# Layer norm, top-2 mixture of experts and causal grouped attention, residual sum

A Trainium2 kernel in raw Bass, and a series of changes to it. Each change is traced through the code, then its result is given.

The kernel loads `x` into `acc`, normalises each token tile, splits it into a high and a low fp16 part, and lets PE transpose both, which ACT copies into `xt`. A gate picks two of eight experts per token; a loop over `e` runs the expert products on PE through four PSUM banks, while DVE and ACT apply bias and relu and add the result to `acc`, and SP streams the next expert into `we32` and slices of the attention weights into `scan`. Attention then runs as a software pipeline of pairs: PE fills scores, transposes, values and projections, ACT does exponentials and all high parts except that of the probabilities, and DVE does masking, that high part, low parts and the sums into `acc`. `pr`, `ps_split` and `pT` have two slots by head parity, and `gen`, `sco`, `tra` and `att` have two PSUM banks each. Order between engines, and between dependent instructions of one engine other than PE's accumulating matmuls, comes from counted semaphores.

## The inputs

The reference program's inputs, by name, type and shape:

~~~text
L0_attn_hidden_states: float32 [4, 512, 512]
L0_attn_w_q: float32 [512, 4096]
L0_attn_w_k: float32 [512, 1024]
L0_attn_w_v: float32 [512, 1024]
L0_attn_w_o: float32 [4096, 512]
L0_ffn_W_gate: float32 [512, 8]
L0_ffn_b_gate: float32 [8]
L0_ffn_W_e: float32 [8, 512, 512]
L0_ffn_b_e: float32 [8, 512]
~~~

## The kernel

This version passes the check below.

~~~python
from contextlib import ExitStack
import concourse.bass as bass
from concourse import mybir
ALU = mybir.AluOpType
ACT = mybir.ActivationFunctionType
AX_X = mybir.AxisListType.X
F32 = mybir.dt.float32
F16 = mybir.dt.float16
I32 = mybir.dt.int32
U32 = mybir.dt.uint32
ABSMAX = bass.bass_isa.ReduceOp.absmax
P = 128
HEAD = 128
EPS = 1e-5
MASKED = -3.0e38
LOWEST = -3.4e38
HI, LO = 0, 1
PARTS = ((HI, HI), (HI, LO), (LO, HI))
def attention_moe(nc, x, w_q, w_k, w_v, w_o, w_gate, b_gate, w_e, b_e, out):
    B, S, D = x.shape
    T = B * S
    NT = T // P
    KT = D // P
    NKV = w_k.shape[1] // HEAD
    NQ = w_q.shape[1] // HEAD
    R = NQ // NKV
    NE = w_gate.shape[1]
    QT = S // P
    NIT = NKV * B
    NH = NIT * R
    assert (P, KT, R, QT, B, NE) == (128, 4, 4, 4, 4, 8)
    SCORE_AT = {3: 0, 2: 512, 0: 896, 1: 1024}
    SCORE_FILLS = ((3,), (2, 0), (1,))
    CAUSAL = P * QT * (QT + 1) // 2
    PT_AT = {0: 0, 1: 512, 3: 896, 2: 1024}
    PT_FILL = 1024
    ctx = ExitStack()
    with ctx:
        def sb(name, shape, dt, where=ctx):
            return where.enter_context(nc.sbuf_tensor(name, shape, dt))
        def pb(name, shape, dt):
            return ctx.enter_context(nc.psum_tensor(name, shape, dt))
        def sem(name):
            return ctx.enter_context(nc.semaphore(name))
        acc = sb("acc", [P, NT, D], F32)
        xt = sb("xt", [P, 2, KT, T], F16)
        wst = sb("wst", [P, 1280], F32)
        wst_q = wst[:, 0:512].rearrange("p (k c) -> p k c", k=KT)
        wst_o = wst[:, 512:1024]
        wst_k = wst[:, 1024:1152]
        wst_v = wst[:, 1152:1280]
        wq = sb("wq", [P, 2 * R, 2, KT, HEAD], F16)
        wk = sb("wk", [P, 2, KT, 2, HEAD], F16)
        wv = sb("wv", [P, 2, KT, 2, HEAD], F16)
        wo = sb("wo", [P, 2 * R, 2, D], F16)
        ident = sb("ident", [P, P], F16)
        causal = sb("causal", [P, S], F32)
        wmax = sb("wmax", [P, 4, NE], F32)
        wmax4 = sb("wmax4", [P, 4], F32)
        wall4 = sb("wall4", [P, 4], F32)
        wpow = sb("wpow", [P, 4], F32)
        winv = sb("winv", [P, 4], F32)
        wscale = sb("wscale", [P, 4], F32)
        score_scale = sb("score_scale", [P, 1], F32)
        neg_score_scale = sb("neg_score_scale", [P, 1], F32)
        out_scale = sb("out_scale", [P, 1], F32)
        tmp1 = sb("tmp1", [P, 2], F32)
        early = ExitStack()
        xn = sb("xn", [P, 2, D], F32, early)
        xs = sb("xs", [P, 2, 2, D], F16, early)
        bn = sb("bn", [P, NT, 6], F32, early)
        mv = sb("mv", [P, NT, 2], F32, early)
        std = sb("std", [P, NT], F32, early)
        rstd = sb("rstd", [P, NT], F32, early)
        eps = sb("eps", [P, 1], F32, early)
        wg32 = sb("wg32", [P, KT, NE], F32, early)
        wg = sb("wg", [P, 2, KT, NE], F16, early)
        bg = sb("bg", [P, NE], F32, early)
        iota8 = sb("iota8", [P, NE], F32, early)
        logits = sb("logits", [P, NT, NE], F32, early)
        top8 = sb("top8", [P, NT, 8], F32, early)
        top8i = sb("top8i", [P, NT, 8], U32, early)
        top2 = sb("top2", [P, NT, 2], F32, early)
        is1 = sb("is1", [P, NT, NE], F32, early)
        is2 = sb("is2", [P, NT, NE], F32, early)
        half = sb("half", [P, NT, NE], F32, early)
        we32 = sb("we32", [P, KT, D], F32, early)
        we = sb("we", [P, 2, 2, KT, D], F16, early)
        be = sb("be", [P, NE, D], F32, early)
        emax = sb("emax", [P, NE + 1], F32, early)
        eall = sb("eall", [P, NE + 1], F32, early)
        epow = sb("epow", [P, NE + 1], F32, early)
        einv = sb("einv", [P, NE + 1], F32, early)
        escale = sb("escale", [P, NE + 1], F32, early)
        eundo = sb("eundo", [P, NE + 1], F32, early)
        pre = sb("pre", [P, 2, D], F32, early)
        act_y = sb("act_y", [P, 2, D], F32, early)
        scan = sb("scan", [P, 5120], F32, early)
        early.close()
        kT = sb("kT", [P, 2, S], F16)
        vs = sb("vs", [P, 2, QT, HEAD], F16)
        qT = sb("qT", [P, 2, 2, S], F16)
        pr = sb("pr", [P, 2, CAUSAL], F32)
        ps_split = sb("ps_split", [P, 2, 2, CAUSAL], F16)
        pT = sb("pT", [P, 2, 2, CAUSAL], F16)
        oT = sb("oT", [P, 2, R, 2, S], F16)
        carrier = sb("carrier", [P, 2, 3], F32)
        rowmax = sb("rowmax", [P, 2, QT], F32)
        negmax = sb("negmax", [P, 2, QT], F32)
        rowsum = sb("rowsum", [P, 2, QT], F32)
        rinv = sb("rinv", [P, 2, QT], F32)
        gen = [pb(f"gen{i}", [P, 512], F32) for i in range(2)]
        sco = [pb(f"sco{i}", [P, 512], F32) for i in range(2)]
        tra = [pb(f"tra{i}", [P, 1024], F16) for i in range(2)]
        att = [pb(f"att{i}", [P, 512], F32) for i in range(2)]
        ring4 = [sco[0], sco[1], att[0], att[1]]
        x_loaded = [sem(f"x_loaded{b}") for b in range(B)]
        gate_loaded = sem("gate_loaded")
        be_loaded = sem("be_loaded")
        we_loaded = sem("we_loaded")
        scan_loaded = sem("scan_loaded")
        w_loaded = sem("w_loaded")
        stored = sem("stored")
        consts = sem("consts")
        dve_chain = sem("dve_chain")
        std_done = sem("std_done")
        stats_done = sem("stats_done")
        xn_done = sem("xn_done")
        xhi_done = sem("xhi_done")
        xlo_done = sem("xlo_done")
        xt_filled = sem("xt_filled")
        xt_done = sem("xt_done")
        emax_done = sem("emax_done")
        eall_done = sem("eall_done")
        escale_done = sem("escale_done")
        wghi_done = sem("wghi_done")
        wg_done = sem("wg_done")
        gate_filled = sem("gate_filled")
        half_done = sem("half_done")
        wehi_done = sem("wehi_done")
        we_done = sem("we_done")
        y_filled = sem("y_filled")
        y_free = sem("y_free")
        relu_done = sem("relu_done")
        y_added = sem("y_added")
        scan_free = sem("scan_free")
        wmax_done = sem("wmax_done")
        wall_done = sem("wall_done")
        wscale_done = sem("wscale_done")
        w_hi = sem("w_hi")
        w_ready = sem("w_ready")
        q_filled, q_hi, q_ready = sem("q_filled"), sem("q_hi"), sem("q_ready")
        k_filled, k_hi, k_ready = sem("k_filled"), sem("k_hi"), sem("k_ready")
        v_filled, v_hi, v_ready = sem("v_filled"), sem("v_hi"), sem("v_ready")
        s_filled = sem("s_filled")
        s_masked = sem("s_masked")
        bias_ready = sem("bias_ready")
        exp_done = sem("exp_done")
        rinv_done = sem("rinv_done")
        p_hi = sem("p_hi")
        p_split = sem("p_split")
        pt_filled, pt_ready = sem("pt_filled"), sem("pt_ready")
        o_filled, o_hi, o_ready = sem("o_filled"), sem("o_hi"), sem("o_ready")
        out_filled, out_added = sem("out_filled"), sem("out_added")
        x_v = x.rearrange("b (t p) d -> b p t d", p=P)
        out_v = out.rearrange("b (t p) d -> b p t d", p=P)
        wq_v = w_q.rearrange("(k p) c -> p k c", p=P)
        wk_v = w_k.rearrange("(k p) c -> p k c", p=P)
        wv_v = w_v.rearrange("(k p) c -> p k c", p=P)
        wo_v = w_o.rearrange("(h p) n -> p h n", p=P)
        scan_v = [(w.rearrange("(p a) n -> p (a n)", p=P), w.shape[0] * w.shape[1] // P // NE)
                  for w in (w_q, w_k, w_v, w_o)]
        SCAN_AT = [sum(n for _, n in scan_v[:i]) for i in range(4)]
        def scanned(i):
            return scan[:, SCAN_AT[i]:SCAN_AT[i] + scan_v[i][1]]
        block = ctx.enter_context(nc.Block())
        @block.sync
        def _(sp):
            for b in range(B):
                sp.dma_start(acc[:, b * QT:(b + 1) * QT, :], x_v[b]).then_inc(x_loaded[b], 16)
                if b == 0:
                    sp.dma_start(wg32[:, :, :], w_gate.rearrange("(k p) e -> p k e", p=P)).then_inc(gate_loaded, 16)
                    sp.dma_start(bg[:, :], b_gate.partition_broadcast(P)).then_inc(gate_loaded, 16)
                    sp.dma_start(we32[:, :, :], w_e[0].rearrange("(k p) n -> p k n", p=P)).then_inc(we_loaded, 16)
            sp.dma_start(be[:, :, :], b_e.partition_broadcast(P)).then_inc(be_loaded, 16)
            with sp.Fori(0, NE) as e:
                sp.wait_ge(we_done, e + 1)
                sp.dma_start(we32[:, :, :],
                             w_e[bass.ds((e + 1) % NE, 1)].rearrange("e (k p) n -> p (e k) n", p=P)
                             ).then_inc(we_loaded, 16)
                sp.wait_ge(scan_free, e + 1)
                for i, (view, n) in enumerate(scan_v):
                    sp.dma_start(scanned(i), view[:, bass.ds(e * n, n)]).then_inc(scan_loaded, 16)
            def load_piece(j, o_too=True):
                h = j % NQ
                sp.dma_start(wst_q, wq_v[:, :, bass.ds(h * HEAD, HEAD)]).then_inc(w_loaded, 16)
                sp.dma_start(wst_k, wk_v[:, bass.ds(h % KT, 1), bass.ds((h // R) * HEAD, HEAD)]).then_inc(w_loaded, 16)
                sp.dma_start(wst_v, wv_v[:, bass.ds(h % KT, 1), bass.ds((h // R) * HEAD, HEAD)]).then_inc(w_loaded, 16)
                sp.dma_start(wst_o, wo_v[:, bass.ds((j + NQ - 2) % NQ, 1), :]).then_inc(w_loaded, 16)
            for j in range(5):
                if j:
                    sp.wait_ge(w_ready, j)
                load_piece(j)
            sp.wait_ge(w_ready, 5)
            load_piece(5)
            with sp.Fori(1, NIT - 1) as it:
                sp.wait_ge(w_ready, it + 5)
                load_piece(it + 5)
            for b in range(B - 1):
                sp.wait_ge(out_added, QT * (NIT - B + b + 1))
                sp.dma_start(out_v[b], acc[:, b * QT:(b + 1) * QT, :]).then_inc(stored, 16)
            for t in range(QT):
                sp.wait_ge(out_added, QT * (NIT - 1) + t + 1)
                sp.dma_start(out_v[B - 1][:, t, :], acc[:, (B - 1) * QT + t, :]).then_inc(stored, 16)
            sp.wait_ge(stored, 16 * (B - 1 + QT))
        @block.gpsimd
        def _(pool):
            pool.memset(ident[:, :], 0.0).then_inc(consts, 1)
            pool.memset(causal[:, :], 0.0).then_inc(consts, 1)
            pool.wait_ge(consts, 2)
            pool.affine_select(out=ident[:, :], in_=ident[:, :], compare_op=ALU.not_equal, fill=1.0, base=0,
                               pattern=[[-1, P]], channel_multiplier=1).then_inc(consts, 1)
            pool.affine_select(out=causal[:, S - P:S], in_=causal[:, S - P:S], compare_op=ALU.is_ge, fill=MASKED,
                               base=0, pattern=[[-1, P]], channel_multiplier=1).then_inc(consts, 1)
            pool.iota(iota8[:, :], pattern=[[1, NE]], base=0, channel_multiplier=0,
                      allow_small_or_imprecise_dtypes=True).then_inc(consts, 1)
            for e in range(NE + 1):
                pool.wait_ge(emax_done, e + 1)
                pool.partition_all_reduce(eall[:, :], emax[:, :], P, ABSMAX).then_inc(eall_done, 1)
            pool.wait_ge(wmax_done, 1)
            pool.partition_all_reduce(wall4[:, :], wmax4[:, :], P, ABSMAX).then_inc(wall_done, 1)
        @block.scalar
        def _(act):
            act.wait_ge(stats_done, 1)
            for b in range(B):
                act.wait_ge(stats_done, b + 2)
                act.activation(std[:, b * QT:(b + 1) * QT], mv[:, b * QT:(b + 1) * QT, 1], ACT.Sqrt,
                               bias=eps[:, 0:1]).then_inc(std_done, 1)
                for t in range(b * QT, (b + 1) * QT):
                    act.wait_ge(xn_done, t + 1)
                    if t >= 2:
                        act.wait_ge(xt_filled, t - 1)
                    act.activation(xs[:, t % 2, HI, :], xn[:, t % 2, :], ACT.Copy).then_inc(xhi_done, 1)
                    act.wait_ge(xt_filled, t + 1)
                    act.activation(xt[:, :, :, t * P:(t + 1) * P],
                                   tra[t % 2][:, :].rearrange("p (s k c) -> p s k c", s=2, k=KT),
                                   ACT.Copy).then_inc(xt_done, 1)
            act.wait_ge(escale_done, 1)
            act.activation(wg[:, HI], wg32[:, :, :], ACT.Copy, scale=escale[:, NE:NE + 1]).then_inc(wghi_done, 1)
            def expert_hi(e):
                act.activation(we[:, bass.ds(e % 2, 1), HI], we32[:, :, :], ACT.Copy,
                               scale=escale[:, bass.ds(e % NE, 1)]).then_inc(wehi_done, 1)
            expert_hi(0)
            act.wait_ge(half_done, 1)
            with act.Fori(0, NE) as e:
                for t in range(NT):
                    act.wait_ge(y_free, NT * e + t + 1 + 4)
                    if t >= 2:
                        act.wait_ge(y_added, NT * e + t - 1)
                    act.activation(act_y[:, t % 2, :], pre[:, t % 2, :], ACT.Relu,
                                   scale=half[:, t, bass.ds(e, 1)]).then_inc(relu_done, 1)
                    if t == 3:
                        act.wait_ge(escale_done, e + 2)
                        expert_hi(e + 1)
            act.wait_ge(wscale_done, 1)
            def weights_hi(j):
                act.wait_ge(w_loaded, 64 * j + 64)
                act.activation(wq[:, bass.ds(j % (2 * R), 1), HI], wst_q, ACT.Copy, scale=wscale[:, 0:1])
                act.activation(wk[:, bass.ds((j // R) % 2, 1), bass.ds(j % KT, 1), HI], wst_k, ACT.Copy,
                               scale=wscale[:, 1:2])
                act.activation(wv[:, bass.ds((j // R) % 2, 1), bass.ds(j % KT, 1), HI], wst_v, ACT.Copy,
                               scale=wscale[:, 2:3])
                act.activation(wo[:, bass.ds((j + 2 * R - 2) % (2 * R), 1), HI], wst_o, ACT.Copy,
                               scale=wscale[:, 3:4]).then_inc(w_hi, 1)
            def q_high(bank, h, slot):
                act.wait_ge(q_filled, h + 1)
                act.activation(qT[:, slot, HI, :], gen[bank][:, :], ACT.Copy).then_inc(q_hi, 1)
            def k_high(bank, it):
                act.wait_ge(k_filled, it + 1)
                act.activation(kT[:, HI, :], gen[bank][:, :], ACT.Copy).then_inc(k_hi, 1)
            def v_high(bank, it):
                act.wait_ge(v_filled, it + 1)
                act.activation(vs[:, HI], gen[bank][:, :].rearrange("p (t d) -> p t d", t=QT),
                               ACT.Copy).then_inc(v_hi, 1)
            def exps(h, slot):
                act.wait_ge(bias_ready, h + 1)
                for i in range(QT):
                    a = SCORE_AT[i]
                    row = pr[:, slot, a:a + P * (i + 1)]
                    last = act.activation(row, row, ACT.Exp, bias=negmax[:, slot, i:i + 1],
                                          scale=score_scale[:, 0:1], accum_out=rowsum[:, slot, i:i + 1])
                last.then_inc(exp_done, 1)
            def pt_copies(h, slot):
                for u in range(3):
                    act.wait_ge(pt_filled, 3 * h + u + 1)
                    bank = tra[(3 * slot + u) % 2]
                    if u < 2:
                        src, dst = bank[:, :], pT[:, slot, u, 0:PT_FILL]
                    else:
                        w = CAUSAL - PT_FILL
                        src, dst = bank[:, 0:2 * w].rearrange("p (s c) -> p s c", s=2), pT[:, slot, :, PT_FILL:CAUSAL]
                    act.activation(dst, src, ACT.Copy).then_inc(pt_ready, 1)
            def o_high(h, it, r):
                act.wait_ge(o_filled, h + 1)
                act.activation(oT[:, bass.ds(it % 2, 1), r, HI, :], att[r % 2][:, :], ACT.Copy).then_inc(o_hi, 1)
            for j in range(5):
                if j:
                    act.wait_ge(w_ready, j)
                weights_hi(j)
            k_high(0, 0)
            for h in range(3):
                q_high((1, 0, 1)[h], h, h % 2)
                if h < 2:
                    exps(h, h)
            def pair(it, first=False, last=False):
                for r in range(R):
                    n = it * R + r
                    if not (last and r >= 1):
                        q_high(Q_BANK[r], n + 3, (r + 1) % 2)
                    pt_copies(n, r % 2)
                    if r == 1 and not last:
                        k_high(1, it + 1)
                    if not (first and r == 0):
                        o_high(n - 1, it if r else it - 1, (r - 1) % R)
                    if r == 0:
                        v_high(1, it)
                    if r == 2 and not last:
                        act.wait_ge(k_filled, it + 2)
                        weights_hi(it + 5)
                    if not (last and r >= 2):
                        exps(n + 2, r % 2)
            pair(0, first=True)
            with act.Fori(1, NIT - 1) as it:
                pair(it)
            pair(NIT - 1, last=True)
            o_high(NH - 1, NIT - 1, R - 1)
        @block.vector
        def _(dve):
            chain = [0]
            def link(ins):
                chain[0] += 1
                ins.then_inc(dve_chain, 1)
                dve.wait_ge(dve_chain, chain[0])
            def powers(allmax, pow2, inv, scale):
                link(dve.tensor_scalar(pow2, allmax, 2.0 ** -60, None, ALU.max))
                link(dve.tensor_scalar(pow2.bitcast(I32), pow2.bitcast(I32), 0x7F800000, None, ALU.bitwise_and))
                link(dve.reciprocal(inv, pow2))
                return dve.tensor_scalar(scale, inv, 8.0, None, ALU.mult)
            dve.memset(eps[:, :], EPS).then_inc(stats_done, 1)
            link(dve.memset(emax[:, :], 0.0))
            dve.memset(tmp1[:, 1:2], 0.0).then_inc(scan_free, 1)
            for b in range(B):
                tiles = range(b * QT, (b + 1) * QT)
                dve.wait_ge(x_loaded[b], 16)
                for t in tiles:
                    ins = dve.bn_stats(bn[:, t, :], acc[:, t, :])
                link(ins)
                for t in tiles:
                    ins = dve.bn_aggr(mv[:, t, :], bn[:, t, :])
                ins.then_inc(stats_done, 1)
                if b == 0:
                    dve.wait_ge(gate_loaded, 32)
                    dve.tensor_reduce(emax[:, NE:NE + 1], wg32[:, :, :], mybir.AxisListType.XY, ALU.max,
                                      apply_absolute_value=True)
                    dve.wait_ge(we_loaded, 16)
                    dve.tensor_reduce(emax[:, 0:1], we32[:, :, :], mybir.AxisListType.XY, ALU.max,
                                      apply_absolute_value=True).then_inc(emax_done, 1)
                dve.wait_ge(std_done, b + 1)
                link(dve.reciprocal(rstd[:, b * QT:(b + 1) * QT], std[:, b * QT:(b + 1) * QT]))
                for t in tiles:
                    if t >= 2:
                        dve.wait_ge(xhi_done, t - 1)
                    dve.tensor_scalar(xn[:, t % 2, :], acc[:, t, :], mv[:, t, 0:1], rstd[:, t:t + 1],
                                      ALU.subtract, ALU.mult).then_inc(xn_done, 1)
                    dve.wait_ge(xhi_done, t + 1)
                    dve.wait_ge(xn_done, t + 1)
                    if t >= 2:
                        dve.wait_ge(xt_filled, t - 1)
                    dve.tensor_tensor(xs[:, t % 2, LO, :], xn[:, t % 2, :], xs[:, t % 2, HI, :],
                                      ALU.subtract).then_inc(xlo_done, 1)
            dve.wait_ge(eall_done, 1)
            link(powers(eall[:, NE:NE + 1], epow[:, NE:NE + 1], einv[:, NE:NE + 1], escale[:, NE:NE + 1]))
            powers(eall[:, 0:1], epow[:, 0:1], einv[:, 0:1], escale[:, 0:1]).then_inc(escale_done, 1)
            link(dve.tensor_scalar(eundo[:, 0:1], epow[:, 0:1], 0.125, None, ALU.mult))
            link(dve.tensor_scalar(eundo[:, NE:NE + 1], epow[:, NE:NE + 1], 0.125, None, ALU.mult))
            dve.wait_ge(escale_done, 1)
            dve.wait_ge(wghi_done, 1)
            dve.scalar_tensor_tensor(out=wg[:, LO], in0=wg32[:, :, :], scalar=escale[:, NE:NE + 1], in1=wg[:, HI],
                                     op0=ALU.mult, op1=ALU.subtract).then_inc(wg_done, 1)
            def expert_lo(e):
                dve.wait_ge(wehi_done, e + 1)
                dve.scalar_tensor_tensor(out=we[:, bass.ds(e % 2, 1), LO].rearrange("p e k n -> p (e k n)"),
                                         in0=we32[:, :, :].rearrange("p k n -> p (k n)"),
                                         scalar=escale[:, bass.ds(e % NE, 1)],
                                         in1=we[:, bass.ds(e % 2, 1), HI].rearrange("p e k n -> p (e k n)"),
                                         op0=ALU.mult, op1=ALU.subtract).then_inc(we_done, 1)
            expert_lo(0)
            dve.wait_ge(gate_filled, 1)
            for t in range(NT):
                ins = dve.scalar_tensor_tensor(out=logits[:, t, :], in0=gen[0][:, t * NE:(t + 1) * NE],
                                               scalar=eundo[:, NE:NE + 1], in1=bg[:, :], op0=ALU.mult, op1=ALU.add)
            link(ins)
            for t in range(NT):
                ins = dve.max(top8[:, t, :], logits[:, t, :])
            link(ins)
            for t in range(NT):
                ins = dve.max_index(top8i[:, t, :], top8[:, t, :], logits[:, t, :])
            link(ins)
            link(dve.tensor_copy(top2[:, :, :], top8i[:, :, 0:2]))
            dve.wait_ge(consts, 5)
            all_iota = iota8[:, :].unsqueeze(1).broadcast_to([P, NT, NE])
            dve.tensor_tensor(is1[:, :, :], all_iota, top2[:, :, 0:1].broadcast_to([P, NT, NE]), ALU.is_equal)
            link(dve.tensor_tensor(is2[:, :, :], all_iota, top2[:, :, 1:2].broadcast_to([P, NT, NE]), ALU.is_equal))
            link(dve.tensor_tensor(is1[:, :, :], is1[:, :, :], is2[:, :, :], ALU.add))
            dve.tensor_scalar(half[:, :, :], is1[:, :, :], 0.5, None, ALU.mult).then_inc(half_done, 1)
            dve.wait_ge(be_loaded, 16)
            dve.memset(tmp1[:, :], 0.0).then_inc(y_free, 4)
            def add_y(e, t):
                dve.wait_ge(relu_done, NT * e + t + 1)
                dve.tensor_tensor(acc[:, t, :], acc[:, t, :], act_y[:, t % 2, :], ALU.add).then_inc(y_added, 1)
            sub = chain[0]
            CH = 4
            with dve.Fori(0, NE) as e:
                step = [0]
                def elink(ins):
                    step[0] += 1
                    ins.then_inc(dve_chain, 1)
                    dve.wait_ge(dve_chain, sub + CH * e + step[0])
                nxt = bass.ds((e + 1) % NE, 1)
                dve.wait_ge(we_loaded, 16 * (e + 2))
                dve.tensor_reduce(emax[:, nxt], we32[:, :, :].rearrange("p k n -> p (k n)"), AX_X, ALU.max,
                                  apply_absolute_value=True).then_inc(emax_done, 1)
                for t in range(NT):
                    dve.wait_ge(y_filled, NT * e + t + 1)
                    if t >= 2:
                        dve.wait_ge(relu_done, NT * e + t - 1)
                    dve.scalar_tensor_tensor(out=pre[:, t % 2, :], in0=ring4[t % 4][:, :],
                                             scalar=eundo[:, bass.ds(e, 1)], in1=be[:, bass.ds(e, 1), :],
                                             op0=ALU.mult, op1=ALU.add).then_inc(y_free, 1)
                    if t >= 1:
                        add_y(e, t - 1)
                    if t == 2:
                        dve.wait_ge(eall_done, e + 2)
                        elink(dve.tensor_scalar(epow[:, nxt], eall[:, nxt], 2.0 ** -60, None, ALU.max))
                        elink(dve.tensor_scalar(epow[:, nxt].bitcast(I32), epow[:, nxt].bitcast(I32), 0x7F800000,
                                                None, ALU.bitwise_and))
                        elink(dve.reciprocal(einv[:, nxt], epow[:, nxt]))
                        elink(dve.tensor_scalar(escale[:, nxt], einv[:, nxt], 8.0, None, ALU.mult))
                        dve.tensor_scalar(eundo[:, nxt], epow[:, nxt], 0.125, None, ALU.mult).then_inc(escale_done, 1)
                    if t == 5:
                        expert_lo(e + 1)
                    if t == 8:
                        dve.wait_ge(scan_loaded, 64 * (e + 1))
                        for i in range(3):
                            dve.tensor_reduce(wmax[:, i, bass.ds(e, 1)], scanned(i), AX_X, ALU.max,
                                              apply_absolute_value=True)
                    if t == 11:
                        dve.tensor_reduce(wmax[:, 3, bass.ds(e, 1)], scanned(3), AX_X, ALU.max,
                                          apply_absolute_value=True).then_inc(scan_free, 1)
                add_y(e, NT - 1)
                assert step[0] == CH
            chain[0] = sub + CH * NE
            dve.wait_ge(scan_free, NE + 1)
            dve.tensor_reduce(wmax4[:, :], wmax[:, :, :], AX_X, ALU.max).then_inc(wmax_done, 1)
            dve.wait_ge(wall_done, 1)
            link(powers(wall4[:, :], wpow[:, :], winv[:, :], wscale[:, :]))
            link(dve.tensor_scalar(tmp1[:, 0:1], wpow[:, 0:1], wpow[:, 1:2], HEAD ** -0.5 / 64, ALU.mult, ALU.mult))
            dve.tensor_copy(score_scale[:, :], tmp1[:, 0:1])
            dve.tensor_scalar(neg_score_scale[:, :], tmp1[:, 0:1], -1.0, None, ALU.mult)
            link(dve.tensor_scalar(out_scale[:, :], wpow[:, 2:3], wpow[:, 3:4], 1.0 / 64, ALU.mult, ALU.mult))
            dve.tensor_copy(tmp1[:, 0:1], out_scale[:, :]).then_inc(wscale_done, 1)
            def weights_lo(j):
                dve.wait_ge(w_hi, j + 1)
                def low(dst, src, high, m):
                    return dve.scalar_tensor_tensor(out=dst, in0=src, scalar=wscale[:, m:m + 1], in1=high,
                                                    op0=ALU.mult, op1=ALU.subtract)
                q = wq[:, bass.ds(j % (2 * R), 1)]
                low(q[:, :, LO].rearrange("p e k c -> p (e k c)"), wst[:, 0:512],
                    q[:, :, HI].rearrange("p e k c -> p (e k c)"), 0)
                for w, src, m in ((wk, wst_k, 1), (wv, wst_v, 2)):
                    a = w[:, bass.ds((j // R) % 2, 1), bass.ds(j % KT, 1)]
                    low(a[:, :, :, LO].rearrange("p a b c -> p (a b c)"), src,
                        a[:, :, :, HI].rearrange("p a b c -> p (a b c)"), m)
                o = wo[:, bass.ds((j + 2 * R - 2) % (2 * R), 1)]
                low(o[:, :, LO].rearrange("p e n -> p (e n)"), wst_o,
                    o[:, :, HI].rearrange("p e n -> p (e n)"), 3).then_inc(w_ready, 1)
            def mask_rows(h, slot):
                if not (isinstance(h, int) and h < 2):
                    dve.wait_ge(p_split, h - 1)
                for u, tiles in enumerate(SCORE_FILLS):
                    dve.wait_ge(s_filled, 3 * h + u + 1)
                    dve.memset(carrier[:, slot, u:u + 1], 0.0)
                    at = 0
                    for i in tiles:
                        w = P * (i + 1)
                        a = SCORE_AT[i]
                        ins = dve.tensor_tensor_reduce(pr[:, slot, a:a + w], sco[(3 * slot + u) % 2][:, at:at + w],
                                                       causal[:, S - w:S], 1.0, LOWEST, ALU.add, ALU.max,
                                                       rowmax[:, slot, i:i + 1])
                        at += w
                    ins.then_inc(s_masked, 1)
                dve.wait_ge(s_masked, 3 * h + 3)
                dve.tensor_scalar(negmax[:, slot, :], rowmax[:, slot, :], neg_score_scale[:, 0:1], None,
                                  ALU.mult).then_inc(bias_ready, 1)
            def split_hi(h, slot):
                dve.wait_ge(exp_done, h + 1)
                dve.reciprocal(rinv[:, slot, :], rowsum[:, slot, :]).then_inc(rinv_done, 1)
                if not (isinstance(h, int) and h < 2):
                    dve.wait_ge(pt_filled, 3 * h - 3)
                dve.wait_ge(rinv_done, h + 1)
                for i in range(QT):
                    a, w = SCORE_AT[i], P * (i + 1)
                    ins = dve.tensor_scalar(ps_split[:, slot, HI, a:a + w], pr[:, slot, a:a + w],
                                            rinv[:, slot, i:i + 1], None, ALU.mult)
                ins.then_inc(p_hi, 1)
            def split_lo(h, slot):
                dve.wait_ge(p_hi, h + 1)
                for i in range(QT):
                    a, w = SCORE_AT[i], P * (i + 1)
                    ins = dve.scalar_tensor_tensor(out=ps_split[:, slot, LO, a:a + w], in0=pr[:, slot, a:a + w],
                                                   scalar=rinv[:, slot, i:i + 1], in1=ps_split[:, slot, HI, a:a + w],
                                                   op0=ALU.mult, op1=ALU.subtract)
                ins.then_inc(p_split, 1)
            def q_low(bank, h, slot):
                dve.wait_ge(q_hi, h + 1)
                dve.tensor_tensor(qT[:, slot, LO, :], gen[bank][:, :], qT[:, slot, HI, :],
                                  ALU.subtract).then_inc(q_ready, 1)
            def k_low(bank, it):
                dve.wait_ge(k_hi, it + 1)
                dve.tensor_tensor(kT[:, LO, :], gen[bank][:, :], kT[:, HI, :], ALU.subtract).then_inc(k_ready, 1)
            def v_low(bank, it):
                dve.wait_ge(v_hi, it + 1)
                dve.tensor_tensor(vs[:, LO].rearrange("p t d -> p (t d)"), gen[bank][:, :],
                                  vs[:, HI].rearrange("p t d -> p (t d)"), ALU.subtract).then_inc(v_ready, 1)
            def o_low(h, it, r):
                dve.wait_ge(o_hi, h + 1)
                o = oT[:, bass.ds(it % 2, 1), r]
                dve.tensor_tensor(o[:, :, LO], att[r % 2][:, :].unsqueeze(1), o[:, :, HI], ALU.subtract).then_inc(o_ready, 1)
            def add_out(bank, it, t):
                dve.wait_ge(out_filled, QT * it + t + 1)
                a = acc[:, bass.ds((it % B) * QT + t, 1), :].rearrange("p e n -> p (e n)")
                dve.scalar_tensor_tensor(out=a, in0=gen[bank][:, :], scalar=out_scale[:, 0:1], in1=a,
                                         op0=ALU.mult, op1=ALU.add).then_inc(out_added, 1)
            for j in range(5):
                weights_lo(j)
            k_low(0, 0)
            for h in range(3):
                q_low((1, 0, 1)[h], h, h % 2)
                if h < 2:
                    mask_rows(h, h)
            split_hi(0, 0)
            split_lo(0, 0)
            def pair(it, first=False, last=False):
                for r in range(R):
                    n = it * R + r
                    if not (last and r >= 2):
                        mask_rows(n + 2, r % 2)
                    more = not (last and r == R - 1)
                    if more:
                        split_hi(n + 1, (r + 1) % 2)
                    if r == 3 and not first:
                        add_out(OUT_BANK[2], it - 1, 2)
                    if not (last and r >= 1):
                        q_low(Q_BANK[r], n + 3, (r + 1) % 2)
                    if more:
                        split_lo(n + 1, (r + 1) % 2)
                    if r == 1 and not last:
                        k_low(1, it + 1)
                    if r == 2 and not first:
                        add_out(OUT_BANK[1], it - 1, 1)
                    if not (first and r == 0):
                        o_low(n - 1, it if r else it - 1, (r - 1) % R)
                    if r == 0:
                        v_low(1, it)
                    if r == 1 and not first:
                        add_out(OUT_BANK[0], it - 1, 0)
                    if r == 3 and not first:
                        add_out(OUT_BANK[3], it - 1, 3)
                    if r == 2 and not last:
                        weights_lo(it + 5)
            pair(0, first=True)
            with dve.Fori(1, NIT - 1) as it:
                pair(it)
            pair(NIT - 1, last=True)
            o_low(NH - 1, NIT - 1, R - 1)
            for t in range(QT):
                add_out(t % 2, NIT - 1, t)
        @block.tensor
        def _(pe):
            def products(dst, pairs):
                n = len(pairs)
                for i, (stat, mov) in enumerate(pairs):
                    for m, (a, b) in enumerate(PARTS):
                        ins = pe.matmul(dst, stat(a), mov(b), start=(i == 0 and m == 0),
                                        stop=(i == n - 1 and m == len(PARTS) - 1))
                return ins
            pe.wait_ge(consts, 5)
            for t in range(NT):
                pe.wait_ge(xhi_done, t + 1)
                pe.wait_ge(xlo_done, t + 1)
                if t >= 2:
                    pe.wait_ge(xt_done, t - 1)
                for s in (HI, LO):
                    for k in range(KT):
                        c = (s * KT + k) * P
                        ins = pe.transpose(tra[t % 2][:, c:c + P], xs[:, t % 2, s, k * P:(k + 1) * P], ident[:, :])
                ins.then_inc(xt_filled, 1)
            pe.wait_ge(wg_done, 1)
            pe.wait_ge(xt_done, NT)
            for t in range(NT):
                for k in range(KT):
                    for a in (HI, LO):
                        for b in (HI, LO):
                            ins = pe.matmul(gen[0][:, t * NE:(t + 1) * NE], xt[:, a, k, t * P:(t + 1) * P], wg[:, b, k, :],
                                            start=(k == 0 and a == HI and b == HI),
                                            stop=(k == KT - 1 and a == LO and b == LO))
            ins.then_inc(gate_filled, 1)
            with pe.Fori(0, NE) as e:
                pe.wait_ge(we_done, e + 1)
                for t in range(NT):
                    pe.wait_ge(y_free, NT * e + t + 1)
                    products(ring4[t % 4][:, :],
                             [(lambda a, k=k: xt[:, a, k, t * P:(t + 1) * P],
                               lambda b, k=k: we[:, bass.ds(e % 2, 1), b, k, :]) for k in range(KT)]).then_inc(y_filled, 1)
            def tokens(part, k, it, lo=0, n=S):
                return xt[:, part, k, bass.ds((it % B) * S + lo, n)]
            def fill_q(bank, h, it, r):
                w = bass.ds(((it // B) % 2) * R + r, 1)
                products(gen[bank][:, :], [(lambda a, k=k: wq[:, w, a, k, :], lambda b, k=k: tokens(b, k, it))
                                           for k in range(KT)]).then_inc(q_filled, 1)
            def fill_k(bank, it):
                w = bass.ds((it // B) % 2, 1)
                products(gen[bank][:, :], [(lambda a, k=k: wk[:, w, k, a, :], lambda b, k=k: tokens(b, k, it))
                                           for k in range(KT)]).then_inc(k_filled, 1)
            def fill_v(bank, it):
                w = bass.ds((it // B) % 2, 1)
                for t in range(QT):
                    ins = products(gen[bank][:, t * HEAD:(t + 1) * HEAD],
                                   [(lambda a, k=k: tokens(a, k, it, t * P, P), lambda b, k=k: wv[:, w, k, b, :])
                                    for k in range(KT)])
                ins.then_inc(v_filled, 1)
            def fill_scores(h, slot):
                pe.wait_ge(q_ready, h + 1)
                for u, tiles in enumerate(SCORE_FILLS):
                    if not (isinstance(h, int) and 3 * h + u < 2):
                        pe.wait_ge(s_masked, 3 * h + u - 1)
                    at = 0
                    for i in tiles:
                        w = P * (i + 1)
                        ins = products(sco[(3 * slot + u) % 2][:, at:at + w],
                                       [(lambda a: qT[:, slot, a, i * P:(i + 1) * P], lambda b: kT[:, b, 0:w])])
                        at += w
                    ins.then_inc(s_filled, 1)
            def transpose_p(h, slot):
                pe.wait_ge(p_split, h + 1)
                for u in range(3):
                    if not (isinstance(h, int) and 3 * h + u < 2):
                        pe.wait_ge(pt_ready, 3 * h + u - 1)
                    for part, j in ((u, 0), (u, 1), (u, 3)) if u < 2 else ((HI, 2), (LO, 2)):
                        for i in range(j, QT):
                            a = SCORE_AT[i] + j * P
                            c = PT_AT[j] % PT_FILL + (i - j) * P + (part * 2 * P if u == 2 else 0)
                            ins = pe.transpose(tra[(3 * slot + u) % 2][:, c:c + P], ps_split[:, slot, part, a:a + P],
                                               ident[:, :])
                    ins.then_inc(pt_filled, 1)
            def fill_o(h, slot):
                pe.wait_ge(pt_ready, 3 * h + 3)
                if not (isinstance(h, int) and h < 2):
                    pe.wait_ge(o_ready, h - 1)
                for j in range(QT):
                    w = S - j * P
                    for m, (a, b) in enumerate(PARTS):
                        ins = pe.matmul(att[slot][:, j * P:S], vs[:, a, j, :], pT[:, slot, b, PT_AT[j]:PT_AT[j] + w],
                                        start=(j == 0 and m == 0), stop=(j == QT - 1 and m == len(PARTS) - 1))
                ins.then_inc(o_filled, 1)
            def fill_out(bank, it, t):
                if t == 0:
                    pe.wait_ge(o_ready, R * it + R)
                w = (it // B) % 2
                products(gen[bank][:, :],
                         [(lambda a, r=r: oT[:, bass.ds(it % 2, 1), r, a, t * P:(t + 1) * P],
                           lambda b, r=r: wo[:, bass.ds(w * R + r, 1), b, :]) for r in range(R)]).then_inc(out_filled, 1)
            pe.wait_ge(y_free, NE * NT + 4)
            pe.wait_ge(w_ready, 5)
            fill_k(0, 0)
            fill_q(1, 0, 0, 0)
            pe.wait_ge(k_ready, 1)
            fill_q(0, 1, 0, 1)
            fill_scores(0, 0)
            fill_q(1, 2, 0, 2)
            fill_scores(1, 1)
            def pair(it, first=False, last=False):
                for r in range(R):
                    n = it * R + r
                    if r == 2 and not last:
                        pe.wait_ge(k_ready, it + 2)
                    if not (last and r >= 2):
                        fill_scores(n + 2, r % 2)
                    if r == 1:
                        pe.wait_ge(w_ready, NIT + 4 if last else it + 5)
                    if r == 3 and not first:
                        if last:
                            pe.wait_ge(v_ready, NIT)
                        else:
                            pe.wait_ge(q_ready, n + 3)
                        fill_out(1, it - 1, 2)
                    if not (last and r >= 1):
                        if r == 0:
                            pe.wait_ge(q_ready, n + 3)
                        elif r == 1:
                            pe.wait_ge(q_ready, n + 3)
                        elif r == 2:
                            pe.wait_ge(k_ready, it + 2)
                        elif first:
                            pe.wait_ge(q_ready, n + 2)
                        else:
                            pe.wait_ge(out_added, QT * (it - 1) + 2)
                        nit = it if r == 0 else it + 1
                        fill_q(Q_BANK[r], n + 3, nit, (r + 3) % R)
                    transpose_p(n, r % 2)
                    if r == 1 and not last:
                        pe.wait_ge(v_ready, it + 1)
                        fill_k(1, it + 1)
                    if r == 2 and not first:
                        pe.wait_ge(out_added, QT * (it - 1) + 1)
                        fill_out(0, it - 1, 1)
                    if not (first and r == 0):
                        if r == 1:
                            pe.wait_ge(v_ready, it + 1)
                        fill_o(n - 1, (r + 1) % 2)
                    if r == 0:
                        if first:
                            pe.wait_ge(q_ready, 3)
                        else:
                            pe.wait_ge(q_ready, n + 4)
                        fill_v(1, it)
                    if r == 1 and not first:
                        pe.wait_ge(q_ready, NH if last else n + 4)
                        fill_out(0, it - 1, 0)
                    if r == 3 and not first:
                        pe.wait_ge(out_added, QT * (it - 1) + 3)
                        fill_out(1, it - 1, 3)
            pair(0, first=True)
            with pe.Fori(1, NIT - 1) as it:
                pair(it)
            pair(NIT - 1, last=True)
            fill_o(NH - 1, 1)
            for t in range(QT):
                pe.wait_ge(out_added, QT * (NIT - 1) + t - 1)
                fill_out(t % 2, NIT - 1, t)
Q_BANK = (0, 0, 1, 0)
OUT_BANK = (0, 0, 1, 1)
_INS = ['L0_attn_hidden_states', 'L0_attn_w_q', 'L0_attn_w_k', 'L0_attn_w_v', 'L0_attn_w_o', 'L0_ffn_W_gate',
        'L0_ffn_b_gate', 'L0_ffn_W_e', 'L0_ffn_b_e']
def kernel(**inputs):
    import numpy as _np
    import concourse.bacc as _bacc
    from concourse import mybir as _mybir
    from concourse.bass_utils import run_bass_kernel_spmd as _run
    nc = _bacc.Bacc("TRN2", target_bir_lowering=False, num_devices=1)
    arrays, args = {}, []
    for name in _INS:
        a = _np.ascontiguousarray(inputs[name])
        arrays[f"in_{name}_dram"] = a
        args.append(nc.dram_tensor(f"in_{name}_dram", a.shape, _mybir.dt.from_np(a.dtype), kind="ExternalInput").ap())
    shape = inputs[_INS[0]].shape
    args.append(nc.dram_tensor("out_0_dram", shape, F32, kind="ExternalOutput").ap())
    attention_moe(nc, *args)
    r = _run(nc, [arrays], core_ids=[0])
    return r.results[0]["out_0_dram"]
~~~

## The check

Each version is built for the chip and then run in the instruction-level simulator with its race detector on. The run must end, and the outputs must be finite and agree with the reference within bounds. A version can fail by a data race (a PSUM bank conflict among them), a semaphore race, a deadlock, NaN or inf, wrong values, a read of memory that it has not written, or a refusal by the build. The simulator fills memory that was never written with NaN and refuses most reads of bytes that still belong to an earlier tile.

## Change 1, to the kernel above

~~~diff
--- before.py
+++ after.py
@@ -143,7 +143,7 @@
         y_free = sem("y_free")
         relu_done = sem("relu_done")
         y_added = sem("y_added")
-        scan_free = sem("scan_free")
+        scan_done = sem("scan_done")
         wmax_done = sem("wmax_done")
         wall_done = sem("wall_done")
         wscale_done = sem("wscale_done")
@@ -188,7 +188,7 @@
                 sp.dma_start(we32[:, :, :],
                              w_e[bass.ds((e + 1) % NE, 1)].rearrange("e (k p) n -> p (e k) n", p=P)
                              ).then_inc(we_loaded, 16)
-                sp.wait_ge(scan_free, e + 1)
+                sp.wait_ge(scan_done, e)
                 for i, (view, n) in enumerate(scan_v):
                     sp.dma_start(scanned(i), view[:, bass.ds(e * n, n)]).then_inc(scan_loaded, 16)
             def load_piece(j, o_too=True):
@@ -348,7 +348,6 @@
                 return dve.tensor_scalar(scale, inv, 8.0, None, ALU.mult)
             dve.memset(eps[:, :], EPS).then_inc(stats_done, 1)
             link(dve.memset(emax[:, :], 0.0))
-            dve.memset(tmp1[:, 1:2], 0.0).then_inc(scan_free, 1)
             for b in range(B):
                 tiles = range(b * QT, (b + 1) * QT)
                 dve.wait_ge(x_loaded[b], 16)
@@ -456,11 +455,11 @@
                                               apply_absolute_value=True)
                     if t == 11:
                         dve.tensor_reduce(wmax[:, 3, bass.ds(e, 1)], scanned(3), AX_X, ALU.max,
-                                          apply_absolute_value=True).then_inc(scan_free, 1)
+                                          apply_absolute_value=True).then_inc(scan_done, 1)
                 add_y(e, NT - 1)
                 assert step[0] == CH
             chain[0] = sub + CH * NE
-            dve.wait_ge(scan_free, NE + 1)
+            dve.wait_ge(scan_done, NE)
             dve.tensor_reduce(wmax4[:, :], wmax[:, :, :], AX_X, ALU.max).then_inc(wmax_done, 1)
             dve.wait_ge(wall_done, 1)
             link(powers(wall4[:, :], wpow[:, :], winv[:, :], wscale[:, :]))
@@ -732,7 +731,7 @@
                         if first:
                             pe.wait_ge(q_ready, 3)
                         else:
-                            pe.wait_ge(q_ready, n + 4)
+                            pe.wait_ge(out_added, QT * (it - 1))
                         fill_v(1, it)
                     if r == 1 and not first:
                         pe.wait_ge(q_ready, NH if last else n + 4)
~~~

The change renames `scan_free` to `scan_done`, drops its initial increment and lowers both waits on it by one, and makes PE wait on `out_added` instead of `q_ready` before `fill_v`. Two things are to be checked: whether every earlier reader of `gen[1]` has finished when `fill_v(1, it)` overwrites it, and whether each DMA into `scan` starts only after the reductions of the previous slice.

For `it >= 2`, PE's last fill of `gen[1]` is in `r == 3` of the preceding pair: output tile 3 of iteration `it - 2`. `add_out` reads it and raises `out_added` to `QT * (it - 2) + 4`, which equals the new target `QT * (it - 1)`. At `it = 1` that target is 0, and the last filler is `fill_q` for head 5. PE has by then passed `pe.wait_ge(q_ready, h + 1)` in `fill_scores(6, 0)`, so `q_ready` is at least 7. `q_low` for head 5 brings it to 6, after ACT's `q_hi`. All readers of `gen[1]` have finished.

`scan` has no user before `e = 0`, so a wait for 0 suffices there. For later rounds SP waits for `scan_done` to reach `e`, raised by the fourth reduction of round `e - 1`, at `t == 11`; the other three are issued at `t == 8`. The Trainium skill's PSUM page gives VectorE a strict FIFO queue and fires attached increments on completion, so one count covers all four. The loop gives `NE` increments, which meets DVE's final wait.

Verdict: it passes the check.

Result: the version passed the check.

## Change 2, to the kernel above

~~~diff
--- before.py
+++ after.py
@@ -574,10 +574,12 @@
                         v_low(1, it)
                     if r == 1 and not first:
                         add_out(OUT_BANK[0], it - 1, 0)
+                    if r == 2 and not first:
+                        add_out(OUT_BANK[1], it - 1, 1)
+                    if r == 3 and not last:
+                        weights_lo(it + 5)
                     if r == 3 and not first:
                         add_out(OUT_BANK[3], it - 1, 3)
-                    if r == 2 and not last:
-                        weights_lo(it + 5)
             pair(0, first=True)
             with dve.Fori(1, NIT - 1) as it:
                 pair(it)
@@ -639,9 +641,11 @@
                                    [(lambda a, k=k: tokens(a, k, it, t * P, P), lambda b, k=k: wv[:, w, k, b, :])
                                     for k in range(KT)])
                 ins.then_inc(v_filled, 1)
-            def fill_scores(h, slot):
-                pe.wait_ge(q_ready, h + 1)
-                for u, tiles in enumerate(SCORE_FILLS):
+            def fill_scores(h, slot, fills=(0, 1, 2)):
+                if 0 in fills:
+                    pe.wait_ge(q_ready, h + 1)
+                for u in fills:
+                    tiles = SCORE_FILLS[u]
                     if not (isinstance(h, int) and 3 * h + u < 2):
                         pe.wait_ge(s_masked, 3 * h + u - 1)
                     at = 0
~~~

The change adds an `add_out(OUT_BANK[1], it - 1, 1)` call to DVE's `r == 2` step, moves `weights_lo(it + 5)` to `r == 3`, and gives `fill_scores` a `fills` argument. Two things are to be checked: whether each `fill_out` tile enters `acc` once and raises `out_added` once, and whether `w_ready` from the moved `weights_lo` still reaches its waiters on PE and SP without a cycle.

DVE's `pair` already contains `add_out(OUT_BANK[1], it - 1, 1)` under `r == 2`, ahead of `o_low`, and that line stays. The added copy after `o_low` makes two calls for one `fill_out(0, it - 1, 1)`. Both wait for `out_filled` at `QT * (it - 1) + 2`, so the second wait is already met, and both read and write the same slice of `acc`. Between them DVE waits only for `o_hi`, which follows PE's `fill_o`; that waits for `pt_ready` and `o_ready`, never for the first call's `out_added`. At `it = 1` the second read of `acc` is unordered against the first write.

A second fault is that the tile is summed twice and `out_added` rises five times in every pair but the first. The race comes first, at the second call itself, while outputs are compared after the run.

The moved `weights_lo(it + 5)` raises `w_ready` to `it + 6`. PE at `r == 1` and SP both wait for `it + 5`, supplied one pair earlier, so no cycle forms. `fill_scores` keeps all three fills by default.

Verdict: it fails with a data race.

Result: the version failed with a data race.

~~~text
RaceCondition: Single-core race (core 0)
READ(acc) without proper synchronization with prior op WRITE(acc) which is DVE instruction #719, but this READ is only synchronized with DVE instructions through #713.
Prior Instruction I-1750 : DVE TensorScalarPtr out=[dt.float32@acc_set:R[DVE_tmp_1748][[8192, 128], [1, 512]]] in=[dt.float32@gen0_set:[[512, 128], [1, 512]], dt.float32@out_scale_set:[[1, 128], [1, 1]], dt.float32@acc_set:R[DVE_tmp_1748][[8192, 128], [1, 512]]] op0=AluOpType.mult reverse0=False op1=AluOpType.add reverse1=False apply_transpose=False is_tensor_scalar_addr=False is_scalar_tensor_tensor=True is_tensor_tensor_scan=False negate_second_output=False  update:S[out_added]++1
[cut]
~~~

## Change 3, on top of change 1

~~~diff
--- before.py
+++ after.py
@@ -104,7 +104,6 @@
         ps_split = sb("ps_split", [P, 2, 2, CAUSAL], F16)
         pT = sb("pT", [P, 2, 2, CAUSAL], F16)
         oT = sb("oT", [P, 2, R, 2, S], F16)
-        carrier = sb("carrier", [P, 2, 3], F32)
         rowmax = sb("rowmax", [P, 2, QT], F32)
         negmax = sb("negmax", [P, 2, QT], F32)
         rowsum = sb("rowsum", [P, 2, QT], F32)
@@ -484,11 +483,9 @@
                 low(o[:, :, LO].rearrange("p e n -> p (e n)"), wst_o,
                     o[:, :, HI].rearrange("p e n -> p (e n)"), 3).then_inc(w_ready, 1)
             def mask_rows(h, slot):
-                if not (isinstance(h, int) and h < 2):
-                    dve.wait_ge(p_split, h - 1)
                 for u, tiles in enumerate(SCORE_FILLS):
                     dve.wait_ge(s_filled, 3 * h + u + 1)
-                    dve.memset(carrier[:, slot, u:u + 1], 0.0)
+                    dve.memset(tmp1[:, 1:2], 0.0)
                     at = 0
                     for i in tiles:
                         w = P * (i + 1)
~~~

The change removes `carrier`, points the memset in `mask_rows` at `tmp1[:, 1:2]`, and drops the `p_split` wait there. Two things are to be checked: whether the repeated memsets of `tmp1[:, 1:2]` are ordered against every other access to those bytes, and whether `split_lo(h - 2)` has finished reading its slot of `pr` when `mask_rows(h)` writes that slot.

`mask_rows(0, 0)` issues three memsets of `tmp1[:, 1:2]`, one for each entry of `SCORE_FILLS`. Where `carrier[:, slot, u:u + 1]` gave each fill its own bytes, all three now write the same element. The second memset waits only for `s_filled` at 2. PE raises that count in `fill_scores(0, 0)`, where `3 * h + u < 2` skips the `s_masked` wait for `u = 0` and `u = 1`; the one wait left there before both fills is `q_ready` 1, from `q_low` for head 0, which precedes the first memset. Nothing therefore shows that memset complete when the second writes: a data race on `tmp1`. Both store 0.0 and no line reads `tmp1[:, 1:2]`, so a chip's values would not change through this pair; the detector objects to the missing order.

`pr` is a second fault. `mask_rows(2, 0)` overwrites slot 0 with only an `s_filled` wait, and that count does not depend on `p_split` from `split_lo(0, 0)`. It is met later, since head 0 is masked first.

Verdict: it fails with a data race.

Result: the version failed with a data race.

~~~text
RaceCondition: Single-core race (core 0)
WRITE(tmp1) without proper synchronization with prior op WRITE(tmp1) which is DVE instruction #515, but this WRITE is only synchronized with DVE instructions through #514.
Prior Instruction I-1378 : DVE Memset wait:S[s_filled]>=1 out=[dt.float32@tmp1_set+1:[[2, 128], [1, 1]]] mode=Const constant=0 
Current Instruction I-1381 : DVE Memset wait:S[s_filled]>=2 out=[dt.float32@tmp1_set+1:[[2, 128], [1, 1]]] mode=Const constant=0 
~~~

## Change 4, on top of change 1

~~~diff
--- before.py
+++ after.py
@@ -224,8 +224,11 @@
                                base=0, pattern=[[-1, P]], channel_multiplier=1).then_inc(consts, 1)
             pool.iota(iota8[:, :], pattern=[[1, NE]], base=0, channel_multiplier=0,
                       allow_small_or_imprecise_dtypes=True).then_inc(consts, 1)
-            for e in range(NE + 1):
-                pool.wait_ge(emax_done, e + 1)
+            pool.wait_ge(emax_done, 1)
+            pool.partition_all_reduce(eall[:, :], emax[:, :], P, ABSMAX).then_inc(eall_done, 1)
+            with pool.Fori(0, NE) as e:
+                pool.wait_ge(emax_done, e + 2)
+                pool.wait_ge(escale_done, 1)
                 pool.partition_all_reduce(eall[:, :], emax[:, :], P, ABSMAX).then_inc(eall_done, 1)
             pool.wait_ge(wmax_done, 1)
             pool.partition_all_reduce(wall4[:, :], wmax4[:, :], P, ABSMAX).then_inc(wall_done, 1)
~~~

The change issues Pool's first `partition_all_reduce` into `eall` alone and the other eight from a `Fori` that also waits for `escale_done` to reach 1. Two things are to be checked: whether the `emax_done`, `escale_done` and `eall_done` counts let Pool and DVE each advance in every round, and whether each rewrite of `eall` comes after DVE's reads of the previous result.

`emax_done` gets one increment from the reduction of `we32` in the `b == 0` block and one at the start of each expert round, nine in all. Pool consumes 1 before its loop and `e + 2`, that is 2 to 9, inside it. DVE waits for `eall_done` 1 before the opening `powers` calls and for `e + 2` at `t == 2` of round `e`; Pool's first reduction gives 1 and trip `e` gives `e + 2`. In each round DVE raises `emax_done` before it waits for `eall_done`. `escale_done` reaches 1 after the opening `powers`, which need `eall_done` 1 and nothing from the loop, so that extra wait closes no circle.

DVE's opening reads of `eall[:, NE:NE + 1]` and `eall[:, 0:1]` are each followed by a `link` wait before the increment of `escale_done` is issued. Trip 0 waits for that increment. For trip `e >= 1`, round `e - 1` read `eall[:, nxt]` inside `elink`, so DVE saw that read complete before issuing the reduction that brings `emax_done` to `e + 2`. Every rewrite of `eall` follows its readers.

Verdict: it passes the check.

Result: the version passed the check.

## Change 5, on top of change 1

~~~diff
--- before.py
+++ after.py
@@ -731,7 +731,7 @@
                         if first:
                             pe.wait_ge(q_ready, 3)
                         else:
-                            pe.wait_ge(out_added, QT * (it - 1))
+                            pe.wait_ge(q_ready, n + 4)
                         fill_v(1, it)
                     if r == 1 and not first:
                         pe.wait_ge(q_ready, NH if last else n + 4)
~~~

The change makes PE wait for `q_ready` to reach `n + 4`, instead of `out_added` reaching `QT * (it - 1)`, before `fill_v(1, it)` in every pair but the first. Two things are to be checked: whether that count implies that `add_out` for the last tile in `gen[1]` has finished, and whether ACT and DVE can reach that count without waiting for `v_filled` from this `fill_v`.

In `r == 0`, `n` is `4 * it`, and `q_ready` reaches `n + 4` through `q_low` for head `n + 3`. For `it >= 2` the last tile in `gen[1]` is output tile 3 of iteration `it - 2`, read by the `add_out(OUT_BANK[3], it - 1, 3)` that ends the preceding pair, whose `it` is one less. That call stands ahead of this `q_low` in VectorE's strict FIFO queue, with all of `mask_rows(n + 2, 0)` and its `s_masked` wait in between, so the count covers the read. At `it = 1` the bank last held the fill for head 5; its `q_low` gives 6, below the 8 awaited.

For that count DVE needs `q_hi` `n + 4`, ACT needs `q_filled` `n + 4`, and PE issues this `fill_q` before `fill_v`. Earlier in the step DVE needs `s_filled` from `fill_scores(n + 2, 0)`, also ahead of `fill_v`, and `exp_done` `n + 2` and `pt_filled` `3 * n` from the preceding pair. ACT's `v_high` and DVE's `v_low` both follow their query work. No circle forms. In the last pair the target is `NH`, which the query step kept at `r == 0` supplies.

Verdict: it passes the check.

Result: the version passed the check.
